# A change to a kernel

A Trainium2 kernel in Tile for eight cores. Each change is traced through the code before it is run; then its result is given, and at the end why.

## The inputs

From the reference program:

~~~python
kernel_name = 'mk_macaron_d1_jaxref_r8_9120e1'
_drawn_inputs = setup_float32
def setup_float32(seed: int=0):
    np.random.seed(seed)
    _w = jnp.asarray
    def _L0_attn_setup():
        import jax, jax.numpy as jnp
        import numpy as np
        import math
        NUM_HEADS = 16
        ROPE_BASE = 10000.0
        def _rope_cos_sin(seq_len, head_dim, dtype):
            half = head_dim // 2
            inv_freq = 1.0 / ROPE_BASE ** (jnp.arange(0, head_dim, 2, dtype=jnp.float32) / head_dim)
            t = jnp.arange(seq_len, dtype=jnp.float32)
            freqs = jnp.einsum('i,j->ij', t, inv_freq)
            cos = jnp.cos(freqs).astype(dtype)[None, None]
            sin = jnp.sin(freqs).astype(dtype)[None, None]
            return (cos, sin)
        def _apply_rope(x, cos, sin):
            half = x.shape[-1] // 2
            x1, x2 = (x[..., :half], x[..., half:])
            return jnp.concatenate([x1 * cos - x2 * sin, x2 * cos + x1 * sin], axis=-1)
        key = jax.random.key(0)
        ks = jax.random.split(key, 5)
        B, S, H = (2, 256, 256)
        scale = 1.0 / math.sqrt(H)
        return {'hidden_states': jax.random.normal(ks[0], (B, S, H), dtype=jnp.float32), 'Wq': jax.random.normal(ks[1], (H, H), dtype=jnp.float32) * scale, 'Wk': jax.random.normal(ks[2], (H, H), dtype=jnp.float32) * scale, 'Wv': jax.random.normal(ks[3], (H, H), dtype=jnp.float32) * scale, 'Wo': jax.random.normal(ks[4], (H, H), dtype=jnp.float32) * scale}
    _L0_attn_in = _L0_attn_setup()
    def _L0_ffn_setup():
        import jax, jax.numpy as jnp
        import numpy as np
        B, S, D = (2, 128, 256)
        E, F, TOP_K = (8, 176, 2)
        key = jax.random.key(0)
        k1, k2, k3, k4, k5 = jax.random.split(key, 5)
        scale = 0.02
        return {'hidden_states': jax.random.normal(k1, (B, S, D), jnp.float32), 'gate_w': jax.random.normal(k2, (E, D), jnp.float32) * scale, 'w_gate': jax.random.normal(k3, (E, D, F), jnp.float32) * scale, 'w_up': jax.random.normal(k4, (E, D, F), jnp.float32) * scale, 'w_down': jax.random.normal(k5, (E, F, D), jnp.float32) * scale}
    _L0_ffn_in = _L0_ffn_setup()
    _d = {'L0_attn_hidden_states': _L0_attn_in['hidden_states'], 'L0_attn_Wq': _L0_attn_in['Wq'], 'L0_attn_Wk': _L0_attn_in['Wk'], 'L0_attn_Wv': _L0_attn_in['Wv'], 'L0_attn_Wo': _L0_attn_in['Wo'], 'L0_ffn_gate_w': _L0_ffn_in['gate_w'], 'L0_ffn_w_gate': _L0_ffn_in['w_gate'], 'L0_ffn_w_up': _L0_ffn_in['w_up'], 'L0_ffn_w_down': _L0_ffn_in['w_down']}
    _x0 = _d['L0_attn_hidden_states']
    _d['L0_attn_hidden_states'] = jax.random.normal(jax.random.fold_in(jax.random.key(0), 1), (4, 1024, 256), dtype=_x0.dtype)
    del _x0
    return _d
def setup_float32(seed=0):
    import zlib
    import numpy as np
    out = dict(_drawn_inputs(seed))
    spreads = {}
    factors = {'L0_ffn_gate_w': 6.682,
     'L0_ffn_w_gate': 5.861,
     'L0_ffn_w_up': 5.803,
     'L0_ffn_w_down': 5.792}
    for name, (base, spread) in spreads.items():
        noise = np.random.default_rng([zlib.crc32(name.encode()), seed]).standard_normal(out[name].shape)
        drawn = base * np.exp(spread * noise) if base else spread * noise
        out[name] = jnp.asarray(drawn.astype(out[name].dtype))
    for name, factor in factors.items():
        out[name] = (out[name] * factor).astype(out[name].dtype)
    return out
def setup_inputs():
    return {k: jnp.asarray(v).astype(jnp.bfloat16) for k, v in setup_float32(0).items()}
~~~

## The kernel

This version passes the check below.

~~~python
import numpy as np
import concourse.bass as bass
from concourse import mybir
from concourse.libnrt import (
    PhysicalAddress,
    get_dma_mask_from_physical,
    logical_to_physical_core_id,
)
F32, BF16, F16 = mybir.dt.float32, mybir.dt.bfloat16, mybir.dt.float16
AF = mybir.ActivationFunctionType
ALU = mybir.AluOpType
AX = mybir.AxisListType
NODE = 128
P = 128
D = 256
E = 8
FF = 176
J = 11
HSC = 2.0**-6
def input_shard_spec():
    return {"L0_attn_hidden_states": (("core_a", "core_b"), None, None)}
def _tables():
    inv = 1.0 / 10000.0 ** (np.arange(0, 16, 2, dtype=np.float32) / np.float32(16))
    t = (2 * np.arange(512)[None, :] + np.arange(2)[:, None]).astype(np.float32)
    dim = np.arange(P) % 16
    ang = t[:, None, :] * inv[dim % 8].astype(np.float32)[None, :, None]
    sgn = np.where(dim < 8, -1.0, 1.0)[None, :, None]
    cs = np.stack([np.cos(ang), np.sin(ang) * sgn], 2)
    cs = cs.reshape(2, P, 2, 2, 256).transpose(0, 1, 3, 2, 4)
    return np.ascontiguousarray(cs.reshape(2, P, 1024)).astype(np.float16)
def _consts():
    k = np.arange(P)[:, None]
    q = np.arange(P)[None, :]
    out = np.zeros((2, P, 132), np.float32)
    out[0, :, :128] = k < q
    out[1, :, :128] = k <= q
    par = (np.arange(P) // 16) % 2
    out[:, :, 128] = par == 0
    out[:, :, 129] = par == 1
    return out
def kernel(tc, ins, outs):
    nc = tc.nc
    out = outs[0]
    x_d = ins["L0_attn_hidden_states"]
    cs_d = nc.inline_tensor(_tables(), name="rope_cs")
    cn_d = nc.inline_tensor(_consts(), name="diag_consts")
    pid = nc.sync.partition_id()
    par = pid % 2
    with (
        tc.sbuf_pool(name="per", bufs=1) as per,
        tc.sbuf_pool(name="tmp", bufs=3) as tmp,
        tc.sbuf_pool(name="ptp", bufs=4) as ptp,
        tc.psum_pool(name="pS", bufs=2) as pS,
        tc.psum_pool(name="pV", bufs=1) as pV,
        tc.psum_pool(name="pG", bufs=2) as pG,
        tc.psum_pool(name="pM", bufs=1) as pM,
    ):
        def T(shape, dt, name):
            return per.tile(shape, dt, name=name)
        xs = T([P, 4, D], BF16, "xs")
        xv = x_d.rearrange("b (s p two) d -> two p (b s) d", p=P, two=2)
        nc.sync.dma_start(out=xs[:], in_=xv[bass.ds(par, 1), :, :, :].rearrange("o p s d -> (o p) s d"))
        gw = T([E, D], BF16, "gw")
        nc.scalar.dma_start(out=gw[:], in_=ins["L0_ffn_gate_w"][:, :])
        wgl = T([P, E, 2, FF], BF16, "wgl")
        wul = T([P, E, 2, FF], BF16, "wul")
        nc.scalar.dma_start(out=wgl[:], in_=ins["L0_ffn_w_gate"].rearrange("e (p k) f -> p e k f", k=2))
        nc.sync.dma_start(out=wul[:], in_=ins["L0_ffn_w_up"].rearrange("e (p k) f -> p e k f", k=2))
        wd = T([P, J, D], BF16, "wd")
        nc.sync.dma_start(out=wd[:], in_=ins["L0_ffn_w_down"].rearrange("e f d -> (e f) d").rearrange("(p j) d -> p j d", j=J))
        wraw = T([P, 4, 2, D], BF16, "wraw")
        for i, n in enumerate(("Wq", "Wk", "Wv", "Wo")):
            nc.scalar.dma_start(out=wraw[:, i, :, :], in_=ins["L0_attn_" + n].rearrange("(a p) h -> p a h", p=P))
        cs = T([P, 2, 512], F16, "cs")
        nc.sync.dma_start(out=cs[:], in_=cs_d[bass.ds(par, 1), :, :].rearrange("o p (a c) -> (o p) a c", a=2))
        cn = T([P, 132], F32, "cn")
        nc.sync.dma_start(out=cn[:], in_=cn_d[bass.ds(par, 1), :, :].rearrange("o p c -> (o p) c"))
        wg = T([P, 2, E, FF], BF16, "wg")
        wu = T([P, 2, E, FF], BF16, "wu")
        for k in range(2):
            nc.vector.tensor_copy(wg[:, k, :, :], wgl[:, :, k, :])
        for k in range(2):
            nc.vector.tensor_copy(wu[:, k, :, :], wul[:, :, k, :])
        idf = T([P, P], F32, "idf")
        nc.gpsimd.memset(idf[:], 0.0)
        nc.gpsimd.affine_select(idf[:], idf[:], pattern=[[-1, P]], compare_op=ALU.not_equal, fill=1.0, base=0, channel_multiplier=1)
        idh = T([P, P], F16, "idh")
        nc.vector.tensor_copy(idh[:], idf[:])
        idb = T([P, P], BF16, "idb")
        nc.vector.tensor_copy(idb[:], idf[:])
        ones2 = T([P, 2, 32], BF16, "ones2")
        nc.gpsimd.memset(ones2[:], 0.0)
        nc.gpsimd.memset(ones2[:, 0, 0:16], 1.0)
        nc.gpsimd.memset(ones2[:, 1, 16:32], 1.0)
        mhalf = T([P, 2], F32, "mhalf")
        nc.gpsimd.memset(mhalf[:], -0.5)
        mone = T([P, 2], F32, "mone")
        nc.gpsimd.memset(mone[:], -1.0)
        kvo = [T([P, 1536], F16, f"kvo{i}") for i in range(2)]
        kvt = [T([P, 1536], F16, f"kvt{i}") for i in range(2)]
        for i in range(2):
            nc.gpsimd.memset(kvo[i][:, 512:], 0.0)
        recv = T([P, 2, 8, 512], BF16, "recv")
        maskT = T([P, P], BF16, "maskT")
        nc.vector.tensor_copy(maskT[:], cn[:, 0:128])
        wT = T([P, 4, 2, D], BF16, "wT")
        wR = T([P, 2, 2, D], BF16, "wR")
        for i in range(4):
            for kh in range(2):
                pt = pM.tile([P, D], BF16, name="pm")
                for a in range(2):
                    nc.tensor.transpose(pt[:, a * P:(a + 1) * P], (wraw[:, i, a, kh:D:2] if i < 3 else wraw[:, i, a, kh * P:(kh + 1) * P]), idb[:])
                nc.vector.tensor_copy(wT[:, i, kh, :], pt[:])
                if i < 2:
                    src = wT[:, i, kh, :].rearrange("p (h two d) -> p h two d", two=2, d=8)
                    dst = wR[:, i, kh, :].rearrange("p (h two d) -> p h two d", two=2, d=8)
                    for t in range(2):
                        nc.scalar.copy(dst[:, :, t, :], src[:, :, 1 - t, :])
        gT = T([P, 2, E], BF16, "gT")
        pt = pM.tile([P, 2, E], BF16, name="pm")
        for k in range(2):
            nc.tensor.transpose(pt[:, k, :], gw[:, k:D:2], idb[:E, :E])
        nc.vector.tensor_copy(gT[:], pt[:])
        def lnorm_T(src, name):
            mv = tmp.tile([P, 2, 2], F32, name="mv")
            for s in range(2):
                st = tmp.tile([P, 6], F32, name="st")
                nc.vector.bn_stats(st[:], src[:, s, :])
                nc.vector.bn_aggr(mv[:, s, :], st[:])
            ve = tmp.tile([P, 2], F32, name="ve")
            nc.gpsimd.tensor_scalar(ve[:], mv[:, :, 1], 1e-5, None, ALU.add)
            rs = tmp.tile([P, 2], F32, name="rs")
            nc.gpsimd.tensor_tensor(rs[:], ve[:], mhalf[:], ALU.pow)
            z = tmp.tile([P, 2, D], F16, name="z")
            pt = pM.tile([P, 2, 256], F16, name="pm")
            for s in range(2):
                nc.vector.tensor_scalar(z[:, s, :], src[:, s, :], mv[:, s, 0:1], rs[:, s:s + 1], ALU.subtract, ALU.mult)
                for k in range(2):
                    nc.tensor.transpose(pt[:, k, s * P:(s + 1) * P], z[:, s, k:D:2], idh[:])
            zT = tmp.tile([P, 2, 256], F16, name=name)
            nc.scalar.copy(zT[:], pt[:])
            return zT
        def ffn(src, dst):
            zT = lnorm_T(src, "zT")
            lp = pM.tile([P, 2, E], F32, name="pm")
            for s in range(2):
                for k in range(2):
                    nc.tensor.matmul(lp[:, s, :], zT[:, k, s * P:(s + 1) * P], gT[:, k, :], start=k == 0, stop=k == 1)
            lg = tmp.tile([P, 2, E], F32, name="lg")
            nc.vector.tensor_copy(lg[:], lp[:])
            mx = tmp.tile([P, 2, 8], F32, name="mx")
            dl = tmp.tile([P, 2, E], F32, name="dl")
            for s in range(2):
                nc.vector.max(mx[:, s, :], lg[:, s, :])
                nc.vector.tensor_scalar(dl[:, s, :], lg[:, s, :], mx[:, s, 0:1], None, ALU.subtract)
            ex = tmp.tile([P, 2, E], F32, name="ex")
            nc.scalar.activation(ex[:], dl[:], AF.Exp)
            em = tmp.tile([P, 2, E], F32, name="em")
            sm = tmp.tile([P, 2], F32, name="sm")
            wp = pM.tile([P, 256], F32, name="pm")
            for s in range(2):
                nc.vector.scalar_tensor_tensor(em[:, s, :], lg[:, s, :], mx[:, s, 1:2], ex[:, s, :], ALU.is_ge, ALU.mult, accum_out=sm[:, s:s + 1])
                wrep = tmp.tile([P, E, 16], F16, name="wrep")
                rsm = tmp.tile([P, 1], F32, name="rsm")
                nc.gpsimd.tensor_tensor(rsm[:], sm[:, s:s + 1], mone[:, 0:1], ALU.pow)
                nc.vector.tensor_scalar(wrep[:], em[:, s, :, None].broadcast_to([P, E, 16]), rsm[:], None, ALU.mult)
                nc.tensor.matmul(wp[:, s * P:(s + 1) * P], wrep[:].rearrange("p e c -> p (e c)"), idh[:], start=True, stop=True)
            wb = tmp.tile([P, 256], F16, name="wb")
            nc.scalar.copy(wb[:], wp[:])
            h = tmp.tile([P, J, 256], F16, name="h", bufs=2)
            for j in range(J):
                gu = pG.tile([P, 512], F32, name="gu")
                for i, w in enumerate((wg, wu)):
                    for k in range(2):
                        nc.tensor.matmul(gu[:, i * 256:(i + 1) * 256], w[:, k, :, :].rearrange("p e f -> p (e f)").rearrange("p (c j) -> p j c", j=J)[:, j, :], zT[:, k, :], start=k == 0, stop=k == 1)
                t = tmp.tile([P, 256], F32, name="th")
                nc.scalar.activation(t[:], gu[:, :256], AF.Tanh, scale=0.5)
                a = tmp.tile([P, 256], F32, name="aa")
                nc.vector.scalar_tensor_tensor(a[:], t[:], 1.0, gu[:, :256], ALU.add, ALU.mult)
                b = tmp.tile([P, 256], F16, name="bb")
                nc.vector.scalar_tensor_tensor(b[:], a[:], HSC, gu[:, 256:], ALU.mult, ALU.mult)
                nc.gpsimd.tensor_tensor(h[:, j, :], b[:], wb[:], ALU.mult)
            dp = pM.tile([P, 2, D], F32, name="pm")
            for s in range(2):
                for j in range(J):
                    nc.tensor.matmul(dp[:, s, :], h[:, j, s * P:(s + 1) * P], wd[:, j, :], start=j == 0, stop=j == J - 1)
            nc.vector.scalar_tensor_tensor(dst, dp[:], 0.25 / HSC, src, ALU.mult, ALU.add)
        x1 = [T([P, 2, D], F32, f"x1_{i}") for i in range(2)]
        x2 = [T([P, 2, D], F32, f"x2_{i}") for i in range(2)]
        yb = [T([P, 2, D], BF16, f"yb_{i}") for i in range(2)]
        qz = [T([P, 2, 2, 256], F16, f"qz_{i}") for i in range(2)]
        ctxT = [T([P, 2, 256], F16, f"ctx_{i}") for i in range(2)]
        def rope(which, zT, hh, dst):
            qp = pS.tile([P, 2, 512], F32, name="st")
            for m in range(2):
                for i, w in enumerate((wT, wR)):
                    for k in range(2):
                        nc.tensor.matmul(qp[:, m, i * 256:(i + 1) * 256], w[:, which, k, m * P:(m + 1) * P], zT[:, k, :], start=k == 0, stop=k == 1)
            ab = tmp.tile([P, 2, 512], F16, name="ab")
            nc.vector.tensor_tensor(ab[:], qp[:], cs[:, hh, None, :].broadcast_to([P, 2, 512]), ALU.mult)
            nc.vector.tensor_tensor(dst, ab[:, :, :256], ab[:, :, 256:], ALU.add)
        def qkv(hh):
            zT = lnorm_T(x1[hh], "z2T")
            rope(1, zT, hh, kvo[hh][:, :512].rearrange("p (m c) -> p m c", m=2))
            vp = pM.tile([P, 2, D], F32, name="pm")
            for s in range(2):
                for k in range(2):
                    nc.tensor.matmul(vp[:, s, :], zT[:, k, s * P:(s + 1) * P], wT[:, 2, k, :], start=k == 0, stop=k == 1)
            vo = kvo[hh][:, 512:].rearrange("p (g c) -> p g c", c=64)
            vi = vp[:].rearrange("p s (r c) -> p (s r) c", c=32)
            for e in range(2):
                nc.scalar.copy(vo[:, :, e * 48:e * 48 + 16], vi[:, :, e * 16:e * 16 + 16])
            qf = tmp.tile([P, 2, 256], F16, name="qf")
            rope(0, zT, hh, qf[:])
            for e in range(2):
                nc.vector.tensor_scalar(qz[hh][:, :, e, :], qf[:], cn[:, 128 + e:129 + e], None, ALU.mult)
        def kT(kv, m, g, kb):
            off = m * 256 + (kb % 2) * P
            return kv[kb // 2][32 * g:32 * g + 32, off:off + P]
        def vS(kv, kb, h):
            off = 512 + (kb % 2) * 512 + h * 32
            return kv[kb // 2][:, off:off + 32]
        def attention(qh):
            units = []
            for kb in range(2 * qh + 1):
                units += [(kvo, kb, "own"), (kvt, kb, "oth")]
            units.append((None, 2 * qh + 1, "both"))
            for m in range(2):
                pv = pV.tile([P, 2, 256], F32, name="pv")
                first = True
                for ui, (kv, kb, kind) in enumerate(units):
                    last = ui == len(units) - 1
                    sp = ptp.tile([P, 4, 512], BF16, name="sp")
                    for pp in range(2):
                        st = pS.tile([P, 2, 512], F32, name="st")
                        for e in range(2):
                            for o in range(2 if kind == "both" else 1):
                                for b in range(2):
                                    g = 2 * pp + b
                                    if kind == "both":
                                        c0, w, kvx, q0 = e * 256 + o * P, P, (kvo, kvt)[o], P
                                    else:
                                        c0, w, kvx, q0 = e * 256, 256, kv, 0
                                    nc.tensor.matmul(st[:, b, c0:c0 + w], kT(kvx, m, g, kb), qz[qh][32 * g:32 * g + 32, m, e, q0:], start=True, stop=True)
                        nc.scalar.activation(sp[:, 2 * pp:2 * pp + 2, :], st[:], AF.Exp, scale=0.25)
                        dv = sp[:, 2 * pp:2 * pp + 2, :].rearrange("p b (e c) -> p (b e) c", e=2)
                        if kind == "both" or (kb == 2 * qh and kind == "own"):
                            nc.gpsimd.affine_select(dv[:, :, :P], dv[:, :, :P], pattern=[[0, 4], [1, P]], compare_op=ALU.is_ge,
                                                    fill=0.0, base=0, channel_multiplier=-1)
                        if kind == "both" or (kb == 2 * qh and kind == "oth"):
                            o = P if kind == "both" else 0
                            nc.vector.tensor_tensor(dv[:, :, o:o + P], dv[:, :, o:o + P], maskT[:, None, :].broadcast_to([P, 4, P]), ALU.mult)
                    for e in range(2):
                        for o in range(2 if kind == "both" else 1):
                            if kind == "both":
                                c0, w, kvx, q0 = e * 256 + o * P, P, (kvo, kvt)[o], P
                            else:
                                c0, w, kvx, q0 = e * 256, 256, kv, 0
                            fin = last and e == 1 and o == 1
                            for t in range(2):
                                for g in range(4):
                                    lhs = vS(kvx, kb, m * 8 + 2 * g + e) if t == 0 else ones2[:, e, :]
                                    nc.tensor.matmul(pv[32 * g:32 * g + 32, t, q0:], lhs, sp[:, g, c0:c0 + w],
                                                     start=first and t == 0, stop=fin, skip_group_check=True)
                            first = False
                rden = tmp.tile([P, 256], F32, name="rden")
                nc.vector.reciprocal(rden[:], pv[:, 1, :])
                nc.vector.tensor_tensor(ctxT[qh][:, m, :], pv[:, 0, :], rden[:], ALU.mult)
        def outproj(qh):
            op = pM.tile([P, 2, D], F32, name="pm")
            for s in range(2):
                for m in range(2):
                    nc.tensor.matmul(op[:, s, :], ctxT[qh][:, m, s * P:(s + 1) * P], wT[:, 3, m, :], start=m == 0, stop=m == 1)
            nc.vector.tensor_tensor(x2[qh][:], op[:], x1[qh][:], ALU.add)
        phys = [[logical_to_physical_core_id(l, n, trn_type="TRN2") for l in range(NODE)] for n in range(2)]
        with tc.collective(
            replica_groups=[list(range(8))], sems=4, shared_outs=[kvt[0][:], kvt[1][:], recv[:]]
        ) as cc:
            def exchange(hh):
                for arm in tc.SwitchCoreId([mybir.EngineType.Pool], n=4 * NODE):
                    ph = phys[arm.node_id_4 & 1]
                    me = ph.index(arm.pa.phys)
                    dst = ph[me ^ 1]
                    pa = PhysicalAddress.from_phys(dst)
                    cc.remote_dma(kvt[hh][:], kvo[hh][:], remote_sem=cc.sems[hh], pid=pa.pnc, routing_id=pa.rid,
                                  dma_engine_mask=get_dma_mask_from_physical(arm.pa.phys, dst))
                cc.wait_inc(cc.sems[hh], 16, acquire=[kvt[hh][:]])
            def send_out(hh):
                for arm in tc.SwitchCoreId([mybir.EngineType.Pool], n=4 * NODE):
                    ph = phys[arm.node_id_4 & 1]
                    me = ph.index(arm.pa.phys)
                    r, base = me % 8, me - me % 8
                    dst = ph[base]
                    pa = PhysicalAddress.from_phys(dst)
                    if r:
                        cc.remote_dma(recv[:, hh, r, :], yb[hh][:].rearrange("p s d -> p (s d)"), remote_sem=cc.sems[2 + hh],
                                      pid=pa.pnc, routing_id=pa.rid, dma_engine_mask=get_dma_mask_from_physical(arm.pa.phys, dst))
                    else:
                        total = sum(bin(get_dma_mask_from_physical(ph[base + q], dst)).count("1") for q in range(1, 8))
                        cc.wait_inc(cc.sems[2 + hh], total, acquire=[recv[:]])
                ov = out.rearrange("b (s p two) d -> b two p s d", p=P, two=2)
                with tc.If(pid == 0):
                    for r in range(8):
                        src = yb[hh][:] if r == 0 else recv[:, hh, r, :].rearrange("p (s d) -> p s d", s=2)
                        nc.sync.dma_start(out=ov[r // 2, r % 2, :, 2 * hh:2 * hh + 2, :], in_=src)
            ffn(xs[:, 0:2, :], x1[0][:])
            qkv(0)
            exchange(0)
            ffn(xs[:, 2:4, :], x1[1][:])
            qkv(1)
            exchange(1)
            attention(0)
            outproj(0)
            ffn(x2[0][:], yb[0][:])
            send_out(0)
            attention(1)
            outproj(1)
            ffn(x2[1][:], yb[1][:])
            send_out(1)
~~~

## The check

Each version is built for the chip and then run in the instruction-level simulator with its race detector on. The run must end, and the outputs must be finite and agree with the reference within bounds. A version can fail by a data race, a semaphore race, a deadlock, NaN or inf, wrong values, a read of memory that it has not written, or a refusal by the build. The simulator fills memory that was never written with NaN and refuses most reads of bytes that still belong to an earlier tile. Tile gives a tile its slot at its first write; tiles of one tag take their slots in the order in which the code first writes them, while other ready work may be reordered; a deadlock over slots is found when the kernel is built.

## Change 1, to the kernel above

~~~diff
--- before.py
+++ after.py
@@ -49,7 +49,7 @@
     with (
         tc.sbuf_pool(name="per", bufs=1) as per,
         tc.sbuf_pool(name="tmp", bufs=3) as tmp,
-        tc.sbuf_pool(name="ptp", bufs=4) as ptp,
+        tc.sbuf_pool(name="ptp", bufs=5) as ptp,
         tc.psum_pool(name="pS", bufs=2) as pS,
         tc.psum_pool(name="pV", bufs=1) as pV,
         tc.psum_pool(name="pG", bufs=2) as pG,
@@ -57,224 +57,257 @@
     ):
         def T(shape, dt, name):
             return per.tile(shape, dt, name=name)
-        xs = T([P, 4, D], BF16, "xs")
-        xv = x_d.rearrange("b (s p two) d -> two p (b s) d", p=P, two=2)
-        nc.sync.dma_start(out=xs[:], in_=xv[bass.ds(par, 1), :, :, :].rearrange("o p s d -> (o p) s d"))
         gw = T([E, D], BF16, "gw")
-        nc.scalar.dma_start(out=gw[:], in_=ins["L0_ffn_gate_w"][:, :])
         wgl = T([P, E, 2, FF], BF16, "wgl")
         wul = T([P, E, 2, FF], BF16, "wul")
+        wd = T([P, J, D], BF16, "wd")
+        wraw = T([P, 4, 2, D], BF16, "wraw")
+        xs = T([P, 4, D], BF16, "xs")
+        cs = T([P, 2, 512], F16, "cs")
+        cn = T([P, 132], F32, "cn")
+        xv = x_d.rearrange("b (s p two) d -> two p (b s) d", p=P, two=2)
+        nc.scalar.dma_start(out=gw[:], in_=ins["L0_ffn_gate_w"][:, :])
         nc.scalar.dma_start(out=wgl[:], in_=ins["L0_ffn_w_gate"].rearrange("e (p k) f -> p e k f", k=2))
+        for hh in range(2):
+            nc.sync.dma_start(out=xs[:, 2 * hh:2 * hh + 2, :], in_=xv[bass.ds(par, 1), :, 2 * hh:2 * hh + 2, :].rearrange("o p s d -> (o p) s d"))
         nc.sync.dma_start(out=wul[:], in_=ins["L0_ffn_w_up"].rearrange("e (p k) f -> p e k f", k=2))
-        wd = T([P, J, D], BF16, "wd")
         nc.sync.dma_start(out=wd[:], in_=ins["L0_ffn_w_down"].rearrange("e f d -> (e f) d").rearrange("(p j) d -> p j d", j=J))
-        wraw = T([P, 4, 2, D], BF16, "wraw")
-        for i, n in enumerate(("Wq", "Wk", "Wv", "Wo")):
-            nc.scalar.dma_start(out=wraw[:, i, :, :], in_=ins["L0_attn_" + n].rearrange("(a p) h -> p a h", p=P))
-        cs = T([P, 2, 512], F16, "cs")
+        for i, n in ((1, "Wk"), (2, "Wv"), (0, "Wq"), (3, "Wo")):
+            nc.sync.dma_start(out=wraw[:, i, :, :], in_=ins["L0_attn_" + n].rearrange("(a p) h -> p a h", p=P))
         nc.sync.dma_start(out=cs[:], in_=cs_d[bass.ds(par, 1), :, :].rearrange("o p (a c) -> (o p) a c", a=2))
-        cn = T([P, 132], F32, "cn")
         nc.sync.dma_start(out=cn[:], in_=cn_d[bass.ds(par, 1), :, :].rearrange("o p c -> (o p) c"))
-        wg = T([P, 2, E, FF], BF16, "wg")
-        wu = T([P, 2, E, FF], BF16, "wu")
-        for k in range(2):
-            nc.vector.tensor_copy(wg[:, k, :, :], wgl[:, :, k, :])
-        for k in range(2):
-            nc.vector.tensor_copy(wu[:, k, :, :], wul[:, :, k, :])
+        mhalf = T([P, 2], F32, "mhalf")
+        nc.gpsimd.memset(mhalf[:], -0.5)
         idf = T([P, P], F32, "idf")
         nc.gpsimd.memset(idf[:], 0.0)
         nc.gpsimd.affine_select(idf[:], idf[:], pattern=[[-1, P]], compare_op=ALU.not_equal, fill=1.0, base=0, channel_multiplier=1)
         idh = T([P, P], F16, "idh")
         nc.vector.tensor_copy(idh[:], idf[:])
-        idb = T([P, P], BF16, "idb")
-        nc.vector.tensor_copy(idb[:], idf[:])
+        idb = T([P, 2, P], BF16, "idb")
+        nc.vector.tensor_copy(idb[:, 0, :], idf[:])
+        sw = idb[:, 1, :].rearrange("p (h two d) -> p h two d", two=2, d=8)
+        sf = idf[:].rearrange("p (h two d) -> p h two d", two=2, d=8)
+        for t in range(2):
+            nc.gpsimd.tensor_copy(sw[:, :, t, :], sf[:, :, 1 - t, :])
         ones2 = T([P, 2, 32], BF16, "ones2")
         nc.gpsimd.memset(ones2[:], 0.0)
         nc.gpsimd.memset(ones2[:, 0, 0:16], 1.0)
         nc.gpsimd.memset(ones2[:, 1, 16:32], 1.0)
-        mhalf = T([P, 2], F32, "mhalf")
-        nc.gpsimd.memset(mhalf[:], -0.5)
-        mone = T([P, 2], F32, "mone")
-        nc.gpsimd.memset(mone[:], -1.0)
         kvo = [T([P, 1536], F16, f"kvo{i}") for i in range(2)]
         kvt = [T([P, 1536], F16, f"kvt{i}") for i in range(2)]
-        for i in range(2):
-            nc.gpsimd.memset(kvo[i][:, 512:], 0.0)
-        recv = T([P, 2, 8, 512], BF16, "recv")
+        recv = [T([P, 8, n, D], BF16, f"recv{i}") for i, n in enumerate((2, 1, 1))]
         maskT = T([P, P], BF16, "maskT")
-        nc.vector.tensor_copy(maskT[:], cn[:, 0:128])
-        wT = T([P, 4, 2, D], BF16, "wT")
-        wR = T([P, 2, 2, D], BF16, "wR")
-        for i in range(4):
-            for kh in range(2):
-                pt = pM.tile([P, D], BF16, name="pm")
-                for a in range(2):
-                    nc.tensor.transpose(pt[:, a * P:(a + 1) * P], (wraw[:, i, a, kh:D:2] if i < 3 else wraw[:, i, a, kh * P:(kh + 1) * P]), idb[:])
-                nc.vector.tensor_copy(wT[:, i, kh, :], pt[:])
-                if i < 2:
-                    src = wT[:, i, kh, :].rearrange("p (h two d) -> p h two d", two=2, d=8)
-                    dst = wR[:, i, kh, :].rearrange("p (h two d) -> p h two d", two=2, d=8)
-                    for t in range(2):
-                        nc.scalar.copy(dst[:, :, t, :], src[:, :, 1 - t, :])
+        wT = T([P, 4, 2, 2, D], BF16, "wT")
         gT = T([P, 2, E], BF16, "gT")
-        pt = pM.tile([P, 2, E], BF16, name="pm")
-        for k in range(2):
-            nc.tensor.transpose(pt[:, k, :], gw[:, k:D:2], idb[:E, :E])
-        nc.vector.tensor_copy(gT[:], pt[:])
-        def lnorm_T(src, name):
-            mv = tmp.tile([P, 2, 2], F32, name="mv")
-            for s in range(2):
-                st = tmp.tile([P, 6], F32, name="st")
-                nc.vector.bn_stats(st[:], src[:, s, :])
-                nc.vector.bn_aggr(mv[:, s, :], st[:])
-            ve = tmp.tile([P, 2], F32, name="ve")
-            nc.gpsimd.tensor_scalar(ve[:], mv[:, :, 1], 1e-5, None, ALU.add)
-            rs = tmp.tile([P, 2], F32, name="rs")
-            nc.gpsimd.tensor_tensor(rs[:], ve[:], mhalf[:], ALU.pow)
-            z = tmp.tile([P, 2, D], F16, name="z")
-            pt = pM.tile([P, 2, 256], F16, name="pm")
-            for s in range(2):
-                nc.vector.tensor_scalar(z[:, s, :], src[:, s, :], mv[:, s, 0:1], rs[:, s:s + 1], ALU.subtract, ALU.mult)
-                for k in range(2):
-                    nc.tensor.transpose(pt[:, k, s * P:(s + 1) * P], z[:, s, k:D:2], idh[:])
-            zT = tmp.tile([P, 2, 256], F16, name=name)
-            nc.scalar.copy(zT[:], pt[:])
-            return zT
-        def ffn(src, dst):
-            zT = lnorm_T(src, "zT")
-            lp = pM.tile([P, 2, E], F32, name="pm")
-            for s in range(2):
-                for k in range(2):
-                    nc.tensor.matmul(lp[:, s, :], zT[:, k, s * P:(s + 1) * P], gT[:, k, :], start=k == 0, stop=k == 1)
-            lg = tmp.tile([P, 2, E], F32, name="lg")
-            nc.vector.tensor_copy(lg[:], lp[:])
-            mx = tmp.tile([P, 2, 8], F32, name="mx")
-            dl = tmp.tile([P, 2, E], F32, name="dl")
-            for s in range(2):
-                nc.vector.max(mx[:, s, :], lg[:, s, :])
-                nc.vector.tensor_scalar(dl[:, s, :], lg[:, s, :], mx[:, s, 0:1], None, ALU.subtract)
-            ex = tmp.tile([P, 2, E], F32, name="ex")
-            nc.scalar.activation(ex[:], dl[:], AF.Exp)
-            em = tmp.tile([P, 2, E], F32, name="em")
-            sm = tmp.tile([P, 2], F32, name="sm")
-            wp = pM.tile([P, 256], F32, name="pm")
-            for s in range(2):
-                nc.vector.scalar_tensor_tensor(em[:, s, :], lg[:, s, :], mx[:, s, 1:2], ex[:, s, :], ALU.is_ge, ALU.mult, accum_out=sm[:, s:s + 1])
-                wrep = tmp.tile([P, E, 16], F16, name="wrep")
-                rsm = tmp.tile([P, 1], F32, name="rsm")
-                nc.gpsimd.tensor_tensor(rsm[:], sm[:, s:s + 1], mone[:, 0:1], ALU.pow)
-                nc.vector.tensor_scalar(wrep[:], em[:, s, :, None].broadcast_to([P, E, 16]), rsm[:], None, ALU.mult)
-                nc.tensor.matmul(wp[:, s * P:(s + 1) * P], wrep[:].rearrange("p e c -> p (e c)"), idh[:], start=True, stop=True)
-            wb = tmp.tile([P, 256], F16, name="wb")
-            nc.scalar.copy(wb[:], wp[:])
-            h = tmp.tile([P, J, 256], F16, name="h", bufs=2)
-            for j in range(J):
-                gu = pG.tile([P, 512], F32, name="gu")
-                for i, w in enumerate((wg, wu)):
-                    for k in range(2):
-                        nc.tensor.matmul(gu[:, i * 256:(i + 1) * 256], w[:, k, :, :].rearrange("p e f -> p (e f)").rearrange("p (c j) -> p j c", j=J)[:, j, :], zT[:, k, :], start=k == 0, stop=k == 1)
-                t = tmp.tile([P, 256], F32, name="th")
-                nc.scalar.activation(t[:], gu[:, :256], AF.Tanh, scale=0.5)
-                a = tmp.tile([P, 256], F32, name="aa")
-                nc.vector.scalar_tensor_tensor(a[:], t[:], 1.0, gu[:, :256], ALU.add, ALU.mult)
-                b = tmp.tile([P, 256], F16, name="bb")
-                nc.vector.scalar_tensor_tensor(b[:], a[:], HSC, gu[:, 256:], ALU.mult, ALU.mult)
-                nc.gpsimd.tensor_tensor(h[:, j, :], b[:], wb[:], ALU.mult)
-            dp = pM.tile([P, 2, D], F32, name="pm")
-            for s in range(2):
-                for j in range(J):
-                    nc.tensor.matmul(dp[:, s, :], h[:, j, s * P:(s + 1) * P], wd[:, j, :], start=j == 0, stop=j == J - 1)
-            nc.vector.scalar_tensor_tensor(dst, dp[:], 0.25 / HSC, src, ALU.mult, ALU.add)
+        wg = T([P, 2, E, FF], BF16, "wg")
+        wu = T([P, 2, E, FF], BF16, "wu")
         x1 = [T([P, 2, D], F32, f"x1_{i}") for i in range(2)]
         x2 = [T([P, 2, D], F32, f"x2_{i}") for i in range(2)]
         yb = [T([P, 2, D], BF16, f"yb_{i}") for i in range(2)]
         qz = [T([P, 2, 2, 256], F16, f"qz_{i}") for i in range(2)]
-        ctxT = [T([P, 2, 256], F16, f"ctx_{i}") for i in range(2)]
+        ctxT = [T([P, 2, P], F16, f"ctx_{i}") for i in range(4)]
+        uid = [0]
+        def U(shape, dt, name):
+            uid[0] += 1
+            return per.tile(shape, dt, name=f"{name}_u{uid[0]}")
+        def pair_T():
+            pt = pM.tile([P, 2, E], BF16, name="pm")
+            for k in range(2):
+                nc.tensor.transpose(pt[:, k, :], gw[:, k:D:2], idb[:E, 0, :E])
+            nc.vector.tensor_copy(gT[:], pt[:])
+        def weights_T():
+            for i in (1, 2, 0, 3):
+                ns = 2 if i < 2 else 1
+                for kh in range(2):
+                    pt = pV.tile([P, 2, D], F32, name="pv")
+                    for a in range(2):
+                        nc.tensor.matmul(pt[:, :ns, a * P:(a + 1) * P], (wraw[:, i, a, kh:D:2] if i < 3 else wraw[:, i, a, kh * P:(kh + 1) * P]),
+                                         idb[:, :ns, :], start=True, stop=True, skip_group_check=True)
+                    nc.scalar.copy(wT[:, i, kh, :ns, :], pt[:, :ns, :])
+                    yield
+        def lnorm_T(src, ns, zT):
+            mv = U([P, ns, 2], F32, "mv")
+            for s in range(ns):
+                st = U([P, 6], F32, "bst")
+                nc.vector.bn_stats(st[:], src[:, s, :])
+                nc.vector.bn_aggr(mv[:, s, :], st[:])
+            ve = U([P, ns], F32, "ve")
+            nc.vector.tensor_scalar(ve[:], mv[:, :, 1], 1e-5, None, ALU.add)
+            rs = U([P, ns], F32, "rs")
+            nc.gpsimd.tensor_tensor(rs[:], ve[:], mhalf[:, :ns], ALU.pow)
+            yield
+            z = U([P, ns, D], F16, "z")
+            pt = pM.tile([P, 2, ns * P], F16, name="pm")
+            for s in range(ns):
+                nc.vector.tensor_scalar(z[:, s, :], src[:, s, :], mv[:, s, 0:1], rs[:, s:s + 1], ALU.subtract, ALU.mult)
+                for k in range(2):
+                    nc.tensor.transpose(pt[:, k, s * P:(s + 1) * P], z[:, s, k:D:2], idh[:])
+            nc.scalar.copy(zT[:], pt[:])
+            yield
+        def ffn_in(src, ns):
+            st8 = {}
+            n = ns * P
+            zT = U([P, 2, n], F16, "zT")
+            wb = U([P, n], F16, "wb")
+            def steps():
+                yield from lnorm_T(src, ns, zT)
+                lp = pM.tile([P, ns, E], F32, name="pm")
+                for s in range(ns):
+                    for k in range(2):
+                        nc.tensor.matmul(lp[:, s, :], zT[:, k, s * P:(s + 1) * P], gT[:, k, :], start=k == 0, stop=k == 1)
+                lg = U([P, ns, E], F32, "lg")
+                nc.vector.tensor_copy(lg[:], lp[:])
+                mx = U([P, ns, 8], F32, "mx")
+                dl = U([P, ns, E], F32, "dl")
+                for s in range(ns):
+                    nc.vector.max(mx[:, s, :], lg[:, s, :])
+                    nc.vector.tensor_scalar(dl[:, s, :], lg[:, s, :], mx[:, s, 0:1], None, ALU.subtract)
+                ex = U([P, ns, E], F32, "ex")
+                nc.scalar.activation(ex[:], dl[:], AF.Exp)
+                em = U([P, ns, E], F32, "em")
+                sm = U([P, ns], F32, "sm")
+                for s in range(ns):
+                    nc.vector.scalar_tensor_tensor(em[:, s, :], lg[:, s, :], mx[:, s, 1:2], ex[:, s, :], ALU.is_ge, ALU.mult, accum_out=sm[:, s:s + 1])
+                rsm = U([P, ns], F32, "rsm")
+                nc.vector.reciprocal(rsm[:], sm[:])
+                wp = pM.tile([P, n], F32, name="pm")
+                for s in range(ns):
+                    wrep = U([P, E, 16], F16, "wrep")
+                    nc.vector.tensor_scalar(wrep[:], em[:, s, :, None].broadcast_to([P, E, 16]), rsm[:, s:s + 1], None, ALU.mult)
+                    nc.tensor.matmul(wp[:, s * P:(s + 1) * P], wrep[:].rearrange("p e c -> p (e c)"), idh[:], start=True, stop=True)
+                nc.scalar.copy(wb[:], wp[:])
+                yield
+            return zT, wb, steps()
+        def ffn_out(src, dst, ns, zT, wb, plan, tag):
+            n = ns * P
+            h = U([P, J, n], F16, "h")
+            dp = None
+            todo = []
+            def down(j):
+                nonlocal dp
+                if dp is None:
+                    dp = pM.tile([P, ns, D], F32, name="pm")
+                for s in range(ns):
+                    nc.tensor.matmul(dp[:, s, :], h[:, j, s * P:(s + 1) * P], wd[:, j, :], start=j == 0 and s == 0, stop=j == J - 1, skip_group_check=True)
+            j0 = 0
+            for which, nj in plan:
+                nj = min(nj, J - j0)
+                if nj == 0:
+                    break
+                if which == "st":
+                    gu = pS.tile([P, 2 * 512 // (2 * n), 2, n], F32, name="st")
+                else:
+                    gu = pG.tile([P, 512 // (2 * n), 2, n], F32, name="gu")
+                for jj in range(nj):
+                    for i, w in enumerate((wg, wu)):
+                        for k in range(2):
+                            nc.tensor.matmul(gu[:, jj, i, :], w[:, k, :, :].rearrange("p e f -> p (e f)").rearrange("p (c j) -> p j c", j=J)[:, j0 + jj, :], zT[:, k, :], start=k == 0, stop=k == 1, skip_group_check=True)
+                w_ = 512 if which == "st" else 256
+                t = tmp.tile([P, w_], F32, name=f"th{which}{tag}")[:, :nj * n].rearrange("p (a b) -> p a b", a=nj)
+                a = tmp.tile([P, w_], F32, name=f"aa{which}{tag}")[:, :nj * n].rearrange("p (a b) -> p a b", a=nj)
+                b = tmp.tile([P, w_], F16, name=f"bb{which}{tag}")[:, :nj * n].rearrange("p (a b) -> p a b", a=nj)
+                nc.scalar.activation(t, gu[:, :nj, 0, :], AF.Tanh, scale=0.5)
+                nc.vector.scalar_tensor_tensor(a, t, 1.0, gu[:, :nj, 0, :], ALU.add, ALU.mult)
+                nc.vector.scalar_tensor_tensor(b, a, HSC, gu[:, :nj, 1, :], ALU.mult, ALU.mult)
+                nc.gpsimd.tensor_tensor(h[:, j0:j0 + nj, :], b, wb[:, None, :].broadcast_to([P, nj, n]), ALU.mult)
+                todo += range(j0, j0 + nj)
+                while len(todo) > 3:
+                    down(todo.pop(0))
+                j0 += nj
+                yield
+            for j in todo:
+                down(j)
+            nc.vector.scalar_tensor_tensor(dst, dp[:], 0.25 / HSC, src, ALU.mult, ALU.add)
+            yield
         def rope(which, zT, hh, dst):
-            qp = pS.tile([P, 2, 512], F32, name="st")
+            ab = U([P, 2, 512], F16, "ab")
             for m in range(2):
-                for i, w in enumerate((wT, wR)):
+                qp = pG.tile([P, 512], F32, name="gu")
+                for i in range(2):
                     for k in range(2):
-                        nc.tensor.matmul(qp[:, m, i * 256:(i + 1) * 256], w[:, which, k, m * P:(m + 1) * P], zT[:, k, :], start=k == 0, stop=k == 1)
-            ab = tmp.tile([P, 2, 512], F16, name="ab")
-            nc.vector.tensor_tensor(ab[:], qp[:], cs[:, hh, None, :].broadcast_to([P, 2, 512]), ALU.mult)
+                        nc.tensor.matmul(qp[:, i * 256:(i + 1) * 256], wT[:, which, k, i, m * P:(m + 1) * P], zT[:, k, :], start=k == 0, stop=k == 1, skip_group_check=True)
+                nc.vector.tensor_tensor(ab[:, m, :], qp[:], cs[:, hh, :], ALU.mult)
             nc.vector.tensor_tensor(dst, ab[:, :, :256], ab[:, :, 256:], ALU.add)
         def qkv(hh):
-            zT = lnorm_T(x1[hh], "z2T")
+            zT = U([P, 2, 256], F16, "z2T")
+            yield from lnorm_T(x1[hh][:], 2, zT)
             rope(1, zT, hh, kvo[hh][:, :512].rearrange("p (m c) -> p m c", m=2))
+            yield
             vp = pM.tile([P, 2, D], F32, name="pm")
             for s in range(2):
                 for k in range(2):
-                    nc.tensor.matmul(vp[:, s, :], zT[:, k, s * P:(s + 1) * P], wT[:, 2, k, :], start=k == 0, stop=k == 1)
+                    nc.tensor.matmul(vp[:, s, :], zT[:, k, s * P:(s + 1) * P], wT[:, 2, k, 0, :], start=k == 0, stop=k == 1)
             vo = kvo[hh][:, 512:].rearrange("p (g c) -> p g c", c=64)
             vi = vp[:].rearrange("p s (r c) -> p (s r) c", c=32)
             for e in range(2):
                 nc.scalar.copy(vo[:, :, e * 48:e * 48 + 16], vi[:, :, e * 16:e * 16 + 16])
-            qf = tmp.tile([P, 2, 256], F16, name="qf")
+            yield "kv"
+            qf = U([P, 2, 256], F16, "qf")
             rope(0, zT, hh, qf[:])
             for e in range(2):
                 nc.vector.tensor_scalar(qz[hh][:, :, e, :], qf[:], cn[:, 128 + e:129 + e], None, ALU.mult)
+            yield
         def kT(kv, m, g, kb):
             off = m * 256 + (kb % 2) * P
             return kv[kb // 2][32 * g:32 * g + 32, off:off + P]
         def vS(kv, kb, h):
             off = 512 + (kb % 2) * 512 + h * 32
             return kv[kb // 2][:, off:off + 32]
-        def attention(qh):
-            units = []
-            for kb in range(2 * qh + 1):
-                units += [(kvo, kb, "own"), (kvt, kb, "oth")]
-            units.append((None, 2 * qh + 1, "both"))
-            for m in range(2):
-                pv = pV.tile([P, 2, 256], F32, name="pv")
-                first = True
-                for ui, (kv, kb, kind) in enumerate(units):
-                    last = ui == len(units) - 1
-                    sp = ptp.tile([P, 4, 512], BF16, name="sp")
-                    for pp in range(2):
-                        st = pS.tile([P, 2, 512], F32, name="st")
+        def attention(s):
+            units = [(kv, kb) for kb in range(s + 1) for kv in (kvo, kvt)]
+            pv = pV.tile([P, 2, 2, P], F32, name="pv")
+            q0 = (s % 2) * P
+            for ui, (kv, kb) in enumerate(units):
+                for m in range(2):
+                    st = pS.tile([P, 2, 2, 2, P], F32, name="st")
+                    for gp in range(2):
                         for e in range(2):
-                            for o in range(2 if kind == "both" else 1):
-                                for b in range(2):
-                                    g = 2 * pp + b
-                                    if kind == "both":
-                                        c0, w, kvx, q0 = e * 256 + o * P, P, (kvo, kvt)[o], P
-                                    else:
-                                        c0, w, kvx, q0 = e * 256, 256, kv, 0
-                                    nc.tensor.matmul(st[:, b, c0:c0 + w], kT(kvx, m, g, kb), qz[qh][32 * g:32 * g + 32, m, e, q0:], start=True, stop=True)
-                        nc.scalar.activation(sp[:, 2 * pp:2 * pp + 2, :], st[:], AF.Exp, scale=0.25)
-                        dv = sp[:, 2 * pp:2 * pp + 2, :].rearrange("p b (e c) -> p (b e) c", e=2)
-                        if kind == "both" or (kb == 2 * qh and kind == "own"):
-                            nc.gpsimd.affine_select(dv[:, :, :P], dv[:, :, :P], pattern=[[0, 4], [1, P]], compare_op=ALU.is_ge,
-                                                    fill=0.0, base=0, channel_multiplier=-1)
-                        if kind == "both" or (kb == 2 * qh and kind == "oth"):
-                            o = P if kind == "both" else 0
-                            nc.vector.tensor_tensor(dv[:, :, o:o + P], dv[:, :, o:o + P], maskT[:, None, :].broadcast_to([P, 4, P]), ALU.mult)
+                            for b in range(2):
+                                g = 2 * gp + b
+                                nc.tensor.matmul(st[:, b, gp, e, :], kT(kv, m, g, kb), qz[s // 2][32 * g:32 * g + 32, m, e, q0:q0 + P], start=True, stop=True, skip_group_check=True)
+                    sp = ptp.tile([P, 2, 2, 2, P], BF16, name="sp")
+                    nc.scalar.activation(sp[:].rearrange("p a b e q -> p (a b e q)"), st[:].rearrange("p a b e q -> p (a b e q)"), AF.Exp, scale=0.25)
+                    if kb == s:
+                        dv = sp[:].rearrange("p a b e q -> p (a b e) q")
+                        if kv is kvo:
+                            nc.gpsimd.affine_select(dv, dv, pattern=[[0, 8], [1, P]], compare_op=ALU.is_ge, fill=0.0, base=0, channel_multiplier=-1)
+                        else:
+                            nc.vector.tensor_tensor(dv, dv, maskT[:, None, :].broadcast_to([P, 8, P]), ALU.mult)
+                    last = ui == len(units) - 1 and m == 1
                     for e in range(2):
-                        for o in range(2 if kind == "both" else 1):
-                            if kind == "both":
-                                c0, w, kvx, q0 = e * 256 + o * P, P, (kvo, kvt)[o], P
-                            else:
-                                c0, w, kvx, q0 = e * 256, 256, kv, 0
-                            fin = last and e == 1 and o == 1
-                            for t in range(2):
-                                for g in range(4):
-                                    lhs = vS(kvx, kb, m * 8 + 2 * g + e) if t == 0 else ones2[:, e, :]
-                                    nc.tensor.matmul(pv[32 * g:32 * g + 32, t, q0:], lhs, sp[:, g, c0:c0 + w],
-                                                     start=first and t == 0, stop=fin, skip_group_check=True)
-                            first = False
-                rden = tmp.tile([P, 256], F32, name="rden")
-                nc.vector.reciprocal(rden[:], pv[:, 1, :])
-                nc.vector.tensor_tensor(ctxT[qh][:, m, :], pv[:, 0, :], rden[:], ALU.mult)
-        def outproj(qh):
-            op = pM.tile([P, 2, D], F32, name="pm")
-            for s in range(2):
+                        for t in range(2):
+                            for g in range(4):
+                                lhs = vS(kv, kb, m * 8 + 2 * g + e) if t == 0 else ones2[:, e, :]
+                                nc.tensor.matmul(pv[32 * g:32 * g + 32, m, t, :], lhs, sp[:, g % 2, g // 2, e, :],
+                                                 start=ui + m + e + t == 0, stop=last and e + t == 2, skip_group_check=True)
+                    yield
+            rden = U([P, 2, P], F32, "rden")
+            nc.vector.reciprocal(rden[:], pv[:, :, 1, :])
+            nc.vector.tensor_tensor(ctxT[s][:], pv[:, :, 0, :], rden[:], ALU.mult)
+            yield
+        def outproj(s0, ns):
+            op = pM.tile([P, ns, D], F32, name="pm")
+            for s in range(ns):
                 for m in range(2):
-                    nc.tensor.matmul(op[:, s, :], ctxT[qh][:, m, s * P:(s + 1) * P], wT[:, 3, m, :], start=m == 0, stop=m == 1)
-            nc.vector.tensor_tensor(x2[qh][:], op[:], x1[qh][:], ALU.add)
+                    nc.tensor.matmul(op[:, s, :], ctxT[s0 + s][:, m, :], wT[:, 3, m, 0, :], start=m == 0, stop=m == 1)
+            sl = slice(s0 % 2, s0 % 2 + ns)
+            nc.vector.tensor_tensor(x2[s0 // 2][:, sl, :], op[:], x1[s0 // 2][:, sl, :], ALU.add)
+            yield
+        def run(*gens):
+            for g in gens:
+                for _ in g:
+                    pass
+        def chain(*gens):
+            for g in gens:
+                yield from g
+        def mix(a, na, b, nb):
+            for i, _ in enumerate(a):
+                if i % na == na - 1:
+                    for _ in range(nb):
+                        next(b, None)
         phys = [[logical_to_physical_core_id(l, n, trn_type="TRN2") for l in range(NODE)] for n in range(2)]
         with tc.collective(
-            replica_groups=[list(range(8))], sems=4, shared_outs=[kvt[0][:], kvt[1][:], recv[:]]
+            replica_groups=[list(range(8))], sems=6, shared_outs=[kvt[0][:], kvt[1][:], *[r[:] for r in recv]]
         ) as cc:
             def exchange(hh):
                 for arm in tc.SwitchCoreId([mybir.EngineType.Pool], n=4 * NODE):
@@ -284,8 +317,9 @@
                     pa = PhysicalAddress.from_phys(dst)
                     cc.remote_dma(kvt[hh][:], kvo[hh][:], remote_sem=cc.sems[hh], pid=pa.pnc, routing_id=pa.rid,
                                   dma_engine_mask=get_dma_mask_from_physical(arm.pa.phys, dst))
-                cc.wait_inc(cc.sems[hh], 16, acquire=[kvt[hh][:]])
-            def send_out(hh):
+                cc.wait_inc(cc.sems[hh], 16, acquire=[kvt[hh][:]], expected_ns=3000)
+            def send_out(i, s0, ns):
+                y = yb[s0 // 2][:, s0 % 2:s0 % 2 + ns, :]
                 for arm in tc.SwitchCoreId([mybir.EngineType.Pool], n=4 * NODE):
                     ph = phys[arm.node_id_4 & 1]
                     me = ph.index(arm.pa.phys)
@@ -293,27 +327,66 @@
                     dst = ph[base]
                     pa = PhysicalAddress.from_phys(dst)
                     if r:
-                        cc.remote_dma(recv[:, hh, r, :], yb[hh][:].rearrange("p s d -> p (s d)"), remote_sem=cc.sems[2 + hh],
+                        cc.remote_dma(recv[i][:, r, :, :].rearrange("p s d -> p (s d)"), y.rearrange("p s d -> p (s d)"), remote_sem=cc.sems[2 + i],
                                       pid=pa.pnc, routing_id=pa.rid, dma_engine_mask=get_dma_mask_from_physical(arm.pa.phys, dst))
                     else:
                         total = sum(bin(get_dma_mask_from_physical(ph[base + q], dst)).count("1") for q in range(1, 8))
-                        cc.wait_inc(cc.sems[2 + hh], total, acquire=[recv[:]])
+                        cc.wait_inc(cc.sems[2 + i], total, acquire=[recv[i][:]])
                 ov = out.rearrange("b (s p two) d -> b two p s d", p=P, two=2)
                 with tc.If(pid == 0):
                     for r in range(8):
-                        src = yb[hh][:] if r == 0 else recv[:, hh, r, :].rearrange("p (s d) -> p s d", s=2)
-                        nc.sync.dma_start(out=ov[r // 2, r % 2, :, 2 * hh:2 * hh + 2, :], in_=src)
-            ffn(xs[:, 0:2, :], x1[0][:])
-            qkv(0)
+                        src = y if r == 0 else recv[i][:, r, :, :]
+                        nc.sync.dma_start(out=ov[r // 2, r % 2, :, s0:s0 + ns, :], in_=src)
+            pair_T()
+            z0, w0, g0 = ffn_in(xs[:, 0:2, :], 2)
+            z1, w1, g1 = ffn_in(xs[:, 2:4, :], 2)
+            run(g0)
+            for w, wl in ((wg, wgl), (wu, wul)):
+                for k in range(2):
+                    nc.vector.tensor_copy(w[:, k, :, :], wl[:, :, k, :])
+            run(g1)
+            wt = weights_T()
+            solo = [("st", 2), ("gu", 1), ("gu", 1)] * 3
+            main = ffn_out(xs[:, 0:2, :], x1[0][:], 2, z0, w0, solo, 0)
+            next(main), next(main)
+            for i in range(2):
+                nc.gpsimd.memset(kvo[i][:, 512:], 0.0)
+            mix(main, 1, wt, 1)
+            run(wt)
+            nc.vector.tensor_copy(maskT[:], cn[:, 0:128])
+            q0 = qkv(0)
+            for tok in q0:
+                if tok == "kv":
+                    break
             exchange(0)
-            ffn(xs[:, 2:4, :], x1[1][:])
-            qkv(1)
+            run(q0)
+            a0 = chain(attention(0), attention(1))
+            f1 = ffn_out(xs[:, 2:4, :], x1[1][:], 2, z1, w1, [("st", 2), ("st", 2)] + [("gu", 1)] * 7, 1)
+            next(f1), next(f1), next(f1)
+            mix(f1, 1, a0, 1)
+            q1 = qkv(1)
+            for tok in q1:
+                next(a0, None)
+                if tok == "kv":
+                    break
             exchange(1)
-            attention(0)
-            outproj(0)
-            ffn(x2[0][:], yb[0][:])
-            send_out(0)
-            attention(1)
-            outproj(1)
-            ffn(x2[1][:], yb[1][:])
-            send_out(1)
+            run(q1)
+            run(a0)
+            a1 = chain(attention(2), attention(3))
+            over = [("gu", 1)] * 11
+            run(outproj(0, 2))
+            z2, w2, g2 = ffn_in(x2[0][:], 2)
+            mix(g2, 1, a1, 1)
+            mix(ffn_out(x2[0][:], yb[0][:], 2, z2, w2, over, 0), 1, a1, 1)
+            run(outproj(2, 1))
+            z3, w3, g3 = ffn_in(x2[1][:, 0:1, :], 1)
+            mix(g3, 1, a1, 1)
+            mix(ffn_out(x2[1][:, 0:1, :], yb[1][:, 0:1, :], 1, z3, w3, [("gu", 2)] * 6, 1), 1, a1, 1)
+            send_out(0, 0, 2)
+            run(a1)
+            send_out(1, 2, 1)
+            run(outproj(3, 1))
+            z4, w4, g4 = ffn_in(x2[1][:, 1:2, :], 1)
+            run(g4)
+            run(ffn_out(x2[1][:, 1:2, :], yb[1][:, 1:2, :], 1, z4, w4, [("gu", 2), ("gu", 2), ("st", 4), ("st", 4)], 0))
+            send_out(2, 3, 1)
~~~

### Trace

1. Hunks in order.
 - `ptp` goes from 4 to 5 bufs.
 - Loads are reordered. `xs` comes in two halves and `wraw` moves to the sync queue.
 - `idb` becomes [P,2,P], with a half-swapped identity in plane 1. `mone` and `wR` go.
 - `recv` becomes three tiles (n = 2, 1, 1). `wT` becomes [P,4,2,2,D].
 - `U` makes uniquely named `per` tiles.
 - `weights_T` uses plain matmuls into tag `pv`.
 - `ffn` splits into `ffn_in` and `ffn_out`, on tags `pm`, `gu` and `st`.
 - `rope` moves to `gu`.
 - `attention` works per 128 queries, with `st` as [P,2,2,2,P] and `pv` as [P,2,2,P].
 - `outproj` takes `(s0, ns)`. Semaphores go from 4 to 6, and `send_out` has three calls.
 - The driver interleaves generators.

2. SBUF bytes per partition, small tiles rounded to 32.
 - Named `per` tiles: five of 5632 = 28160, `gw` 512, `wraw` 4096, `xs` 2048, `cs` 2048, `cn` 544. Small constants come to 1440, `kvo` and `kvt` 12288, `recv` 16384. `maskT`, `wT` and `gT` are 8480; `x1`, `x2`, `yb`, `qz` and `ctxT` are 16384. Sum 92384.
 - `U` tiles: 3×3616 + 2×1888 for `ffn_in`, 3×5632 + 2×2816 for `h`, 4×2048 for `ab`, 2×3232 for `qkv`, 4×1024 for `rden`. Sum 55904.
 - `tmp`: (5120+2560)×2 tags×3 = 46080. `ptp`: 5×2048 = 10240.
 - Total 204608, against about 208 KiB. It fits by about 8 KiB.

3. PSUM. `st` is 4 KiB in every form: [2,2,256], [4,2,128] and [2,2,2,128] fp32. With two bufs that is 4 banks. `pv` 1, `gu` 2 and `pm` 1 make 8 banks in all.

4. Weights: does the swapped plane give the old `wR`? `sw[:, :, t, :]` takes `sf[:, :, 1 - t, :]`, so column j holds identity column swap(j). The product is `wraw[swap(j), col]`, which is the old copy. For i = 2, 3 only plane 0 is written, and `vp` and `outproj` read index 0. Does the second `start=True` (a = 1) harm the first half? By the Trainium skill's PSUM page it clears bits and not data, and the first half is complete.

5. Slot order for `pm` (one buffer): `dp` stays open across yields. The partners in `mix` are `weights_T` (`pv`) and `attention` (`st`, `pv`, `sp`). None writes `pm`, so no cycle forms. `weights_T` is exhausted by `run(wt)` before `attention` writes `pv`.

6. Trip counts.
 - `solo` gives j0 = 2, 3, 4, 6, 7, 8, 10, 11, then the break and a final yield.
 - `f1` plans 2+2+7 = 11. The last plan is 2+2+4+3.
 - Is `ctxT[2]` written before `outproj(2, 1)`? `attention(2)` needs 12 unit steps plus 1. `g2` gives 3 and `over` gives 12, so 15 ≥ 13. It is written.
 - `attention(3)` ends at `run(a1)`, ahead of `outproj(3, 1)`. `run(a0)` precedes `outproj(0, 2)`.

7. Accumulation in `dp`: `start=j == 0 and s == 0` clears the single bank once. For s = 1, j = 0 the bits are clear, so that matmul overwrites. In `pv`, `start=ui + m + e + t == 0` fires once per g, that is, per quadrant. The first writes at m = 1 and t = 1 find clear bits. Both hold.

8. `pv` writes: four g values go to output partitions 32g of one bank. All use full 128-row operands (`vS`, `ones2`, `sp`), so they are column tiles of one row span. Different column tiles may share a bank.

9. Score writes: which bank does each row tile use? The operands are `kT(kv, m, g, kb)`, i.e. `kv[...][32 * g:32 * g + 32, ...]`, and `qz[...][32 * g:32 * g + 32, ...]`. So g picks the row tile (0, 32, 64, 96). The output is `st[:, b, gp, e, :]`, and one b plane is 2·2·128·4 = 2048 bytes, exactly one bank.
 The issue sequence for ui = 0, m = 0 is:
 - gp 0, e 0: g0→bank 0, g1→bank 1
 - gp 0, e 1: g0→bank 0, g1→bank 1
 - gp 1, e 0: g2→bank 0, g3→bank 1
 - gp 1, e 1: g2→bank 0, g3→bank 1
 Rows 0 and 64 therefore write bank 0, and rows 32 and 96 write bank 1, within one tile.

10. Does anything order g0's second write of bank 0 before g2's first? Only `nc.tensor.matmul` calls lie between, namely one g1 write to bank 1. There is no Exp or other consumer: `nc.scalar.activation` comes after all eight. The Trainium skill's TensorE page says matmuls on distinct row tiles run concurrently, with starts about 4 ns apart. Its PSUM page says different row tiles may not access one PSUM bank at the same time, and that software must synchronize them. Tile leaves two TensorE instructions to queue order, which does not suffice across row tiles. Each write is 128 columns over all four quadrants, so neither the address nor the quadrant separates them. The old code kept `g = 2 * pp + b` with a new `st` tile per pp, so each bank of a tile saw one row tile and Exp stood before reuse. No such wait stands between gp 0 and gp 1. The same happens in every later unit and both m.

11. Remaining attention operands: `sp[:, g % 2, g // 2, e, :]` matches (b, gp). The diagonal masks cover 8 planes of 128. `kT` and `vS` use `kv[kb // 2]`, so s = 0, 1 need only exchange 0, and s = 2, 3 follow exchange 1. `qz[1]` is finished by `run(q1)`.

12. Collective: `recv[i]` sizes match ns 2, 1, 1, and sems 2+i reach 4 of 6. Core 0's wait in `send_out(0)` needs only sends whose exchanges come earlier in every core's order. `expected_ns=3000` goes to a builder call whose definition is not printed; nothing rests on it.

13. Weighing: space, slots, trip counts, accumulation and semaphores close. What stays open is step 10, where row tiles 0 and 64 (and 32 and 96) write one bank with only queue order between them. It recurs in every attention unit, first in `attention(0)`. The forecast is a PSUM bank conflict. The doubt is whether the detector treats row tiles as concurrent, because alternating b keeps adjacent matmuls in different banks.

Verdict before the run: it fails with a data race (chance of passing: 42 in 100).

### Result

The version failed with a data race.

~~~text
concourse.bass_interp.WorkerRaceCondition: Worker process crashed during simulation: 1 (exit code 1), 2 (exit code 1), 3 (exit code 1), 4 (exit code 1), 5 (exit code 1), 6 (exit code 1), 7 (exit code 1), 8 (exit code 1)
Worker 1 raised bass_rust.PsumBankConflict: PSUM bank conflict (core 0): PE WRITE(st_1097) and the earlier PE WRITE(st_1097) both use PSUM bank 2, partitions 0-31, and nothing orders them: the earlier instruction is PE instruction #330 and engine PE is only synchronized with PE instructions through #308. PSUM collision: two Tensor Engine matmuls from different row tiles (stationary operands at SBUF partitions 0 and 64, tiling mode 32x128) write the same PSUM bank quadrant (partitions 0-127 and 0-127) without ordering. The PE array runs different row tiles of one tiling mode concurrently; on tr [cut]
Prior Instruction I-1100 :  PE Matmult wait:S[DVE_88]>=79 out=[dt.float32@st_1097_set+128:[[1024, 128], [1, 128]]] in=[dt.float16@qz_0_172_set+256:[[1024, 32], [1, 128]], dt.float16@kvo0_154_set:[[1536, 32], [1, 128]]] start_tensor_calc=True stop_tensor_calc=True tile_size=(32, 128) tile_position=(0, 0) ldweights=False  layer=timed_kernel
Current Instruction I-1102 :  PE Matmult out=[dt.float32@st_1097_set+256:[[1024, 128], [1, 128]]] in=[dt.float16@qz_0_172_set+65536:[[1024, 32], [1, 128]], dt.float16@kvo0_154_set+98304:[[1536, 32], [1, 128]]] start_tensor_calc=True stop_tensor_calc=True tile_size=(32, 128) tile_position=(64, 0) ldweights=False  layer=timed_kernel
Prior Instruction Traceback:
File "kernel.py", line 366, in kernel
mix(f1, 1, a0, 1)
File "kernel.py", line 307, in mix
next(b, None)
File "kernel.py", line 302, in chain
yield from g
File "kernel.py", line 267, in attention
~~~

## Trying a fix

Steps 9 and 10 found this fault. I-1100 is g = 0, e = 1 at `st_1097` offset 128, rows 0; I-1102 is g = 2, e = 0 at offset 256, rows 64. Both lie in the plane b = 0, PSUM bank 2; PE #330 is unordered, synchronization reaching only #308.

~~~diff
--- before.py
+++ after.py
@@ -259,11 +259,11 @@
             q0 = (s % 2) * P
             for ui, (kv, kb) in enumerate(units):
-                for m in range(2):
+                for gp in range(2):
                     st = pS.tile([P, 2, 2, 2, P], F32, name="st")
-                    for gp in range(2):
+                    for m in range(2):
                         for e in range(2):
                             for b in range(2):
                                 g = 2 * gp + b
-                                nc.tensor.matmul(st[:, b, gp, e, :], kT(kv, m, g, kb), qz[s // 2][32 * g:32 * g + 32, m, e, q0:q0 + P], start=True, stop=True, skip_group_check=True)
+                                nc.tensor.matmul(st[:, b, m, e, :], kT(kv, m, g, kb), qz[s // 2][32 * g:32 * g + 32, m, e, q0:q0 + P], start=True, stop=True, skip_group_check=True)
                     sp = ptp.tile([P, 2, 2, 2, P], BF16, name="sp")
                     nc.scalar.activation(sp[:].rearrange("p a b e q -> p (a b e q)"), st[:].rearrange("p a b e q -> p (a b e q)"), AF.Exp, scale=0.25)
@@ -274,10 +274,10 @@
                         else:
                             nc.vector.tensor_tensor(dv, dv, maskT[:, None, :].broadcast_to([P, 8, P]), ALU.mult)
-                    last = ui == len(units) - 1 and m == 1
-                    for e in range(2):
+                    for m, e in ((0, 0), (0, 1), (1, 0), (1, 1)):
+                        last = ui == len(units) - 1 and m == 1
                         for t in range(2):
-                            for g in range(4):
+                            for g in (2 * gp, 2 * gp + 1):
                                 lhs = vS(kv, kb, m * 8 + 2 * g + e) if t == 0 else ones2[:, e, :]
-                                nc.tensor.matmul(pv[32 * g:32 * g + 32, m, t, :], lhs, sp[:, g % 2, g // 2, e, :],
+                                nc.tensor.matmul(pv[32 * g:32 * g + 32, m, t, :], lhs, sp[:, g % 2, m, e, :],
                                                  start=ui + m + e + t == 0, stop=last and e + t == 2, skip_group_check=True)
                     yield
~~~

Exchanging the `gp` and `m` loops gives each `st` tile one pair of row tiles, with one g per bank; Exp stands before slot reuse. Tile sizes, the eight mask planes and two yields per unit stay. The new risk is in `pv`: groups 2 and 3 issue `start` after groups 0 and 1 have accumulated, but their quadrants differ and each `start` still fires once. A later hidden fault remains possible; passing is likely. Chance of passing: 83 in 100.

The patched version passed the check.

The pass confirms that giving each bank of an `st` tile a single g closes the reported conflict; the patched version was not run on a chip. It cures the fault and keeps the change's per-128-query attention. Tile sizes, yields and the number of Exp calls stay. Given up is the run of four neighbouring column tiles in `pv`, now two per pass. The printed code shows no other place to mend.

## Why change 1 failed

The deciding rule is in the message and in the Trainium skill's PSUM page: different row tiles of one tiling mode may not access one bank × quadrant at the same time, and software must order them. Before the change each bank of an `st` tile saw one row tile, and Exp read it before the slot was reused. A chip would be harmed as well: the page measures error 1004 at four or more fp32 columns, and these writes have 128.

The trace in hindsight. The forecast was right; steps 9 and 10 decided it, and both hold. The open doubt of step 13, whether alternating b between banks hides the pair, is settled: the checker reports the conflict across the intervening write to the other bank. The traceback through `mix(f1, 1, a0, 1)` fits the forecast's `attention(0)`. The pass of the patched version agrees with steps 2, 3, 5 and 7: space, slots and accumulation closed, and no second fault showed. Step 12 left `expected_ns` open because its definition is not printed, and nothing rested on it.

To carry over. When a change re-lays matmul outputs in PSUM and the matmuls run on different row tiles, list for each bank and 32-partition quadrant the row tiles that write it and the wait that orders two different ones, such as one on the Exp that reads the tile before its slot is reused; TensorE queue order does not separate them.
